# A change to a kernel

A Trainium2 kernel in raw Bass. Each change is traced through the code before it is run; then its result is given, and at the end why.

## The inputs

From the reference program:

~~~python
kernel_name = 'mk_metaformer_d2_conv_nhwc512_r4_a82363'
~~~

The reference program's inputs, by name, type and shape:

~~~text
x: float32 [16, 16, 16, 128]
L0_conv_Wq: float32 [128, 64]
L0_conv_bq: float32 [64]
L0_conv_Wk: float32 [128, 64]
L0_conv_bk: float32 [64]
L0_conv_Wv: float32 [128, 64]
L0_conv_bv: float32 [64]
L0_conv_Wr: float32 [64, 128]
L0_conv_br: float32 [128]
L0_ffn_Wg: float32 [128, 8]
L0_ffn_W1: float32 [8, 128, 512]
L0_ffn_b1: float32 [8, 512]
L0_ffn_W2: float32 [8, 512, 128]
L0_ffn_b2: float32 [8, 128]
L1_conv_kernel: float32 [3, 3, 16, 128]
L1_conv_bias: float32 [128]
L1_ffn_W1: float32 [512, 128]
L1_ffn_b1: float32 [512]
L1_ffn_W2: float32 [512, 512]
L1_ffn_b2: float32 [512]
L1_ffn_W3: float32 [128, 512]
L1_ffn_b3: float32 [128]
~~~

## The kernel

This version passes the check below. Parts that the changes do not touch are left out, as marked.

~~~python
from contextlib import ExitStack
import concourse.bass as bass
from concourse import mybir
F32 = mybir.dt.float32
F16 = mybir.dt.float16
BF16 = mybir.dt.bfloat16
ACT = mybir.ActivationFunctionType
ALU = mybir.AluOpType
AX = mybir.AxisListType
B, HW, C = 16, 16, 128
NPOS = HW * HW
TOK = B * NPOS
TILE = 512
IPT = TILE // NPOS
NT = TOK // TILE
PAIRS = NT // 2
QT = TILE // 128
DIM = 64
NE, HID = 8, 512
MC = HID // 128
TAPS = 9
PAD = HW + 2
STEPS = NPOS - 1
DT = 1.0 / STEPS
# ... lines 25 to 32 left out
GROUPS = NT * NE
SPG = 2
SLOTS = 8 * SPG
SCALE_M = 2.0 ** 8
PRODUCTS = [(layer, m, k) for layer in range(2) for m in range(MC) for k in range(3)]
PER_SLOT = (0, 2, 2, 1, 2, 1, 2, 1, 2, 2, 2, 1, 2, 1, 2, 1)
# ... lines 39 to 45 stand in the diff
S_OUT = S_CONV + 2 * B
CONV_START = 4
CONV_PER_SLOT = (2, 2, 3, 3, 2, 2, 3, 2, 2, 2, 2, 2)
OGB = 4
OG = B // OGB
S_PLAIN = S_OUT + OG
# ... lines 52 to 62 stand in the diff
    with ctx:
        def sb(name, shape, dt=F32):
            return ctx.enter_context(nc.sbuf_tensor(name, shape, dt))
        def sem(name):
            return ctx.enter_context(nc.semaphore(name))
        X = sb("X", [128, TOK])
# ... lines 69 to 71 left out
        D4 = sb("D4", [128, 4, TILE])
        SQ4 = sb("SQ4", [128, 4, TILE])
# ... lines 74 to 81 left out
        V = sb("V", [DIM, 2, TILE])
# ... lines 83 to 120 left out
        NHL = sb("NHL", [128, TOK])
        W1F = NHL[:, :]
        NH = NHL[:, 0:TOK // 2].bitcast(F16)
        NL = NHL[:, TOK // 2:TOK].bitcast(F16)
# ... lines 125 to 130 left out
        CKH, CKL = sb("CKH", [128, TAPS * 128], F16), sb("CKL", [128, TAPS * 128], F16)
# ... lines 132 to 159 left out
        HA, HB = sb("HA", [128, MC, 2, B], F16), sb("HB", [128, MC, 2, B], F16)
# ... lines 161 to 164 left out
        PS = [PSUM[:, i] for i in range(8)]
# ... lines 166 to 177 left out
        pm_n, pm_s, pm_h, pm_g, pm_hi, pm_lo, pm_w, pm_e, pm_x, pm_ln, cv_p = (
            sem("pm_" + k) for k in ("n", "s", "h", "g", "hi", "lo", "w", "e", "x", "ln", "conv"))
# ... lines 180 to 186 left out
        rk_p, rk_r, rk_hi, rk_f, rk_lo = (sem("rk_" + k) for k in ("p", "r", "hi", "f", "lo"))
        rk_u0, rk_ai, rk_uh, rk_u = (sem("rk_" + k) for k in ("u0", "ai", "uh", "u"))
        rk_s, rk_hs, rk_k, rk_yd, rk_y, rk_ys = (sem("rk_" + k) for k in ("s", "hs", "k", "yd", "y", "ys"))
        sp_p, sp_r, sp_hi, sp_f, sp_lo = ([sem(f"sp_{k}{g}") for g in range(3)] for k in ("p", "r", "hi", "f", "lo"))
        def split_count(s, j, lay):
            return 8 * (s - S_PLAIN) + 2 * j + lay
# ... lines 193 to 200 stand in the diff
            return bass.ts(2 * i + par, TILE)
        SMALL = [(WKQ[:, :], wkq), (WV[:, :], wv), (WR[:, :], wr), (BKQ[:, :], bkq),
                 (BV[:, :], bv), (BR[:, :], br), (WG[:, :], wg), (B1[:, :], b1), (B2[:, :], b2),
                 (CB[:, :], cb), (IOTA[:, :], iota), (SELE[:, :, :], sel_e)]
        ODE = [(RB1[:, :], rb1), (RB2[:, :], rb2), (RB3[:, :], rb3), (R1K[:, :], r1), (R2F, r2), (R3F, r3), (R3N, r3n)]
        flat_w, quarters = "p e m n -> p (e m n)", "p (q n) -> p q n"
        def quarter(q):
            parts = [(W1H.rearrange(flat_w), W1L.rearrange(flat_w), W1F, SCALE_M),
# ... lines 209 to 211 left out
                     (CKH[:, :], CKL[:, :], CK[:, :, :].rearrange("p t n -> p (t n)"), SCALE_C)]
            return [(*(a.rearrange(quarters, q=4)[:, bass.ds(q, 1)] for a in p[:3]), p[3]) for p in parts]
        def fused_quarter(q):
            return [(*(a[:, c, bass.ds(q, 1)].rearrange("p k m n -> p k (m n)") for a in (RHU, RLU)),
                     W13F[:, bass.ds(q, 1)], SCALE_U * COEF[c]) for c in range(3)]
# ... lines 217 to 223 left out
        def count(s, j, layer, h):
            return 16 * s + 4 * j + 2 * layer + h + 1
# ... lines 226 to 234 left out
        def moe_round(step, expert, i, late=True):
            def beside(slot):
                if late:
                    expert(i, slot + SLOTS)
                expert(i + 1, slot)
            for r in range(SPG):
                step(SPG * (i + 1) + 1 + r, False, beside, r)
        def moe_tail(step, expert):
            step(S_TAIL, False, lambda slot: expert(GROUPS - 1, slot + SLOTS))
        @block.sync
        def _(sp):
            sp.dma_start(ID[:, :], ident).then_inc(id_in, 16)
            for t in range(NT):
                sp.dma_start(XIN[:, t], x[t * TILE:(t + 1) * TILE, :].rearrange("(q p) c -> p q c", p=128)).then_inc(x_in[t], 16)
# ... lines 249 to 263 left out
            with sp.Fori(1, GROUPS) as g:
                sp.wait_ge(mo_y, PIECES * g)
                sp.dma_start(SC, scores[bass.ds(g, 1), :].partition_broadcast(128)).then_inc(sc_in, 16)
            with sp.Fori(0, OG) as g:
# ... lines 268 to 274 left out
        def _(gp):
# ... lines 276 to 287 left out
            g.tensor_copy(NH, N[:, :]).then_inc(n_hi, 1)
            gp.wait_ge(n_hi, 1)
            for t in range(NT):
                r = g.tensor_tensor(NL[:, bass.ts(t, TILE)], N[:, bass.ts(t, TILE)], NH[:, bass.ts(t, TILE)], ALU.subtract)
# ... lines 292 to 298 left out
            def store(s):
                gp.wait_ge(rk_y, s + 1)
                g.tensor_tensor(YS[:, :, bass.ds(s, 1)], YB[:, :].unsqueeze(2), UNSCALE[:, :].unsqueeze(2), ALU.mult).then_inc(rk_ys, 1)
# ... lines 302 to 304 left out
            def add(i):
                gp.wait_ge(mo_y, PIECES * (i + 1))
                tok = bass.ts(i // NE if isinstance(i, int) else gp.snap(i // NE), TILE)
                g.tensor_tensor(X[:, tok], X[:, tok], TMP, ALU.add).then_inc(mo_x, 1)
            def moe_round(i, late=True):
                s = SPG * (i + 1) + 1
                gelu_low(i + 1, 0)
                base_low(s)
                if late:
                    add(i)
                gelu_low(i + 1, 1)
                store(s)
                gelu_low(i + 1, 2)
                gelu_low(i + 1, 3)
                base_low(s + 1)
                store(s + 1)
# ... lines 321 to 332 left out
            with gp.Fori(0, B) as t:
# ... lines 334 to 340 left out
                g.tensor_tensor(X[:, tok], X[:, tok], TMPC, ALU.add).then_inc(cv_x, 1)
            gp.wait_ge(cv_x, B)
            gp.wait_ge(rk_ys, S_CONV)
            with gp.Fori(0, OG) as i:
                g.tensor_tensor(FIRST_SUM, half_images(X, i, 0), half_images(N, i, 0), ALU.add).then_inc(o_s, 1)
# ... lines 346 to 351 left out
            gp.wait_ge(rk_y, STEPS + 1)
            g.tensor_tensor(YS[:, :, STEPS], YB[:, :], UNSCALE[:, :], ALU.mult).then_inc(rk_ys, 1)
        @block.tensor
        def _(pe):
            mm = nc.tensor.matmul
            def layer_norm(p, beside):
                def mean(t):
                    mm(PS[t][:, :], ONES[:, :], X[:, bass.ts(t, TILE)], start=True, stop=True).then_inc(ln_mean, 1)
                for t in range(NT // 2):
                    mean(t)
                for t in range(NT):
                    pe.wait_ge(ln_sq, NT * p + t + 1)
                    mm(PS[t][:, :], ONES[:, :], SQ4[:, t % 4], start=True, stop=True).then_inc(ln_var, 1)
# ... lines 365 to 387 left out
            def project(i):
                for par in range(2):
                    mm(PS[4 + par][:, :], WKQ[:, :], N[:, tile(i, par)], start=True, stop=True).then_inc(at_pk, 1)
                for par in range(2):
                    mm(PS[6 + par][0:DIM, :], WV[:, :], N[:, tile(i, par)], start=True, stop=True).then_inc(at_pv, 1)
            def attention_round(i, nxt=True):
# ... lines 394 to 413 left out
                for par in range(2):
                    pe.wait_ge(at_ot, 2 * i + par + 1)
                    mm(PB[par][:, :], WR[:, :], OT[:, par], start=True, stop=True).then_inc(at_y, 1)
# ... lines 417 to 420 left out
            with pe.Fori(0, PAIRS - 1) as i:
                attention_round(i)
            attention_round(PAIRS - 1, False)
            def logits(half):
                if half == 0:
                    pe.wait_ge(w_lo, 4)
                    pe.wait_ge(ln_log, NT + NT // 2)
                    for m in range(MC):
                        t = mm(PS[1][:, m:m + 1], R1K[:, bass.ts(m, 128)], RB3[:, :], start=(m == 0), stop=(m == MC - 1))
                    t.then_inc(rk_g0, 1)
                for t in range(NT // 2 * half, NT // 2 * (half + 1)):
                    pe.wait_ge(ln_out, NT + t + 1)
                    for n in range(QT * t, QT * (t + 1)):
                        r = mm(PS[0][:, bass.ts(n, NE)], N[:, bass.ts(n, 128)], WG[:, :], start=True, stop=True)
                if half == 1:
                    r.then_inc(g_l, 1)
            layer_norm(1, logits)
            def turn(half):
                for b in range(B):
                    t = nc.tensor.transpose(PS[4 + b // 4][0:NE, bass.ts(b % 4, 128)], GP[:, 2 * b + half], ID[:, :])
# ... lines 441 to 445 left out
            for e in range(NE):
                t = mm(PS[3][:, bass.ts(e, PT)], SELE[:, e], STC[:, :], start=True, stop=True)
# ... lines 448 to 450 left out
            def down(e):
                pe.wait_ge(pm_lo, e + 1)
                acc = PS[2][:, bass.ts(e, PT)]
                for m in range(MC):
                    c = bass.ts(m, PT)
                    mm(acc, W2H[:, e, m], PGH[:, e % 2, c], start=(m == 0), stop=False)
                    mm(acc, W2L[:, e, m], PGH[:, e % 2, c], start=False, stop=False)
                    t = mm(acc, W2H[:, e, m], PGL[:, e % 2, c], start=False, stop=(m == MC - 1))
                t.then_inc(pm_w, 1)
            for e in range(NE):
                if e >= 2:
                    pe.wait_ge(pm_g, e - 1)
                for m in range(MC):
                    h = PS[e % 2][:, bass.ts(m, PT)]
                    mm(h, W1H[:, e, m], PNH[:, :], start=True, stop=False)
                    mm(h, W1L[:, e, m], PNH[:, :], start=False, stop=False)
                    t = mm(h, W1H[:, e, m], PNL[:, :], start=False, stop=True)
# ... lines 468 to 474 left out
            mm(PA[0][:, 0:PT], ONES[:, :], XP[:, :], start=True, stop=True).then_inc(ln_mean, 1)
            pe.wait_ge(ln_sq, 2 * NT + 1)
            mm(PB[0][:, 0:PT], ONES[:, :], SQ[:, 0, 0:PT], start=True, stop=True).then_inc(ln_var, 1)
            pe.wait_ge(ck_in, 16 * 8)
            pe.wait_ge(pm_ln, 1)
            for n in range(SUB):
                y, x_ = n // 2, n % 2
                t = mm(PA[1][:, 0:B], CK[:, 3 * (y + 1) + x_ + 1], corners(PMO[:, :])[:, :, y, x_],
# ... lines 483 to 485 left out
            mm(PA[0][:, 0:B], ONES[:, :], X1[:, :], start=True, stop=True).then_inc(ln_mean, 1)
            pe.wait_ge(ln_sq, 2 * NT + 2)
            mm(PB[0][:, 0:B], ONES[:, :], SQ[:, 0, 0:B], start=True, stop=True).then_inc(ln_var, 1)
            pe.wait_ge(rk_y, 1)
            for m in range(MC):
                t = mm(PS[3][:, bass.ts(m, B)], R1K[:, bass.ts(m, 128)], Y[:, :], start=(m == 0), stop=(m == MC - 1))
# ... lines 492 to 494 left out
            def inject(lay, ident, what, start):
                for h in range(2):
                    mm(PP[lay][h][:, 0:W], ident[:, :], what[:, 2 * h:2 * h + 2], start=start, stop=False)
            def layer(s, j, lay, hi, lo, src):
                out = PP[1 - lay]
                def low(ks, ms):
                    for m in ms:
                        for k in ks:
                            mm(out[m // 2][:, 2 * B * (m % 2):2 * B * (m % 2) + B], lo[:, k, m], src[:, k, 0],
                               start=False, stop=False)
                def high(ks, ms, stop):
                    for m in ms:
                        for k in ks:
                            t = mm(out[m // 2][:, bass.ts(m % 2, 2 * B)], hi[:, k, m], src[:, k], start=False,
                                   stop=(stop and m % 2 == 1 and k == 3))
                    return t
                pe.wait_ge(rk_hi, count(s, j, lay, 0))
                low((0, 1), range(MC))
                pe.wait_ge(rk_hi, count(s, j, lay, 1))
                low((2, 3), (0, 1))
                low((2,), (2,))
                pe.wait_ge(rk_lo, count(s, j, lay, 0))
                high((0, 1), (0, 1, 2), False)
                high((0,), (3,), False)
                pe.wait_ge(rk_lo, count(s, j, lay, 1))
# ... lines 520 to 523 left out
                high((2, 3), (2, 3), True).then_inc(rk_p, 1)
            def state_high():
                for k in range(MC):
                    mm(PK[:, 0:2 * B], RH3[:, k], HSS[:, k], start=(k == 0), stop=False)
            def state_low():
# ... lines 529 to 536 stand in the diff
                    if lay == 0:
# ... lines 538 to 544 stand in the diff
                            pe.wait_ge(mo_hi, MC * g + m + 1)
                        if k == 2:
                            pe.wait_ge(mo_lo, MC * g + m + 1)
# ... lines 548 to 554 stand in the diff
                    elif stop:
                        t.then_inc(mo_acc, 1)
            def keep_clock():
                mm(PS[7][:, :], CKH[:, 0:128], CKL[:, 0:TILE], start=True, stop=True)
            def statistics(t, slot):
                if 4 <= slot < 11 or slot == SLOTS - 1:
                    keep_clock()
                if slot < 4:
                    r = mm(PS[5][:, bass.ts(slot, 128)], ONES[:, :], X[:, bass.ds(t * TILE + 128 * slot, 128)],
                           start=True, stop=True)
                    if slot == 3:
                        r.then_inc(st_mean, 1)
                q = slot - 11
                if 0 <= q < 4:
                    if q == 0:
                        pe.wait_ge(st_sq, t + 1)
                    r = mm(PS[6][:, bass.ts(q, 128)], ONES[:, :], SQ[:, 0, bass.ts(q, 128)], start=True, stop=True)
                    if q == 3:
                        r.then_inc(st_var, 1)
            def conv(t, slot):
                if slot < CONV_START:
                    keep_clock()
                c = slot - CONV_START
                begin = sum(CONV_PER_SLOT[:max(c, 0)])
                for n in range(begin, begin + CONV_PER_SLOT[c]) if c >= 0 else ():
                    k, tap = n // TAPS, n % TAPS
                    dy, dx = tap // 3, tap % 3
                    if n == 0:
                        pe.wait_ge(cn_h, t + 1)
                    if k == 2 and tap == 0:
                        pe.wait_ge(cn_l, t + 1)
                    r = mm(PS[5][:, 0:NPOS], (CKL if k == 1 else CKH)[:, bass.ts(tap, 128)],
                           (NPL if k == 2 else NPH)[:, dy:dy + HW, dx:dx + HW], start=(n == 0), stop=(n == 3 * TAPS - 1))
                    if n == 3 * TAPS - 1:
                        r.then_inc(cv_p2, 1)
            def step(s, first, beside=lambda slot: None, r=0):
                for j in range(4):
                    if j or not first:
                        pe.wait_ge(rk_s, 4 * s + j)
                    inject(1, IDV, CI[:, 3], True)
                    beside(8 * r + 2 * j)
                    layer(s, j, 0, RH2, RL2, HA)
                    if j == 1 and not first:
                        pe.wait_ge(rk_hs, s)
                        state_high()
                    if j == 2 and not first:
                        state_low()
                    beside(8 * r + 2 * j + 1)
                    if j < 3:
                        pe.wait_ge(rk_u, 4 * s + j + 1)
                        inject(0, IDU, CI[:, COEF_OF[j]], True)
                        inject(0, IDU, UI, False)
                    else:
                        pe.wait_ge(rk_ai, s + 2)
                        pe.wait_ge(rk_u, 4 * s + 4)
                        inject(0, IDU, AI, True)
                        inject(0, IDU, UT, False)
                    layer(s, j, 1, RHU[:, COEF_OF[j]], RLU[:, COEF_OF[j]], HB)
            pe.wait_ge(rk_ai, 1)
            for h in range(2):
                mm(PP[0][h][:, 0:W], IDU[:, :], AI[:, 2 * h:2 * h + 2], start=True, stop=True).then_inc(rk_p, 1)
            pe.wait_ge(n_lo, 1)
            pe.wait_ge(g_sc, 8)
            step(0, True)
            moe_round(step, expert, -1, late=False)
            with pe.Fori(0, GROUPS - 1) as i:
                moe_round(step, expert, i)
            moe_tail(step, expert)
            pe.wait_ge(mo_x, GROUPS)
            with pe.Fori(0, NT) as t:
                for r in range(2):
                    step(S_STAT + 2 * t + r, False, lambda slot, t=t: statistics(t, slot), r)
            pe.wait_ge(np_zero, 2)
            with pe.Fori(0, B) as t:
                for r in range(2):
                    step(S_CONV + 2 * t + r, False, lambda slot, t=t: conv(t, slot), r)
# ... lines 631 to 636 left out
                    r = nc.tensor.transpose(PS[5][:, bass.ts(q, 128)], FIRST_SUM[:, q], ID[:, :])
                    if q == OGB - 1:
                        r.then_inc(o_tr, 1)
                if slot == 7:
                    pe.wait_ge(o_c, i + 1)
# ... lines 642 to 675 stand in the diff
                        state_high()
                    if j == 2:
                        state_low()
                    if j < 3:
                        pe.wait_ge(rk_u, 4 * s + j + 1)
                        split_inject(0, IDU, CI[:, COEF_OF[j]], True)
                        split_inject(0, IDU, UI, False)
                    else:
                        pe.wait_ge(rk_ai, s + 2)
                        pe.wait_ge(rk_u, 4 * s + 4)
                        split_inject(0, IDU, AI, True)
                        split_inject(0, IDU, UT, False)
                    split_layer(s, j, 1, RHU[:, COEF_OF[j]], RLU[:, COEF_OF[j]], HB, False)
            split_step(S_PLAIN, True)
            with pe.Fori(S_PLAIN + 1, STEPS) as s:
                split_step(s, False)
            pe.wait_ge(rk_hs, STEPS)
# ... lines 693 to 700 left out
        def _(act):
# ... lines 702 to 714 left out
            with act.Fori(0, PAIRS) as i:
                for par in range(2):
                    act.wait_ge(x_tr, 2 * i + par + 1)
                    nc.scalar.copy(X[:, tile(i, par)], PA[par][:, :]).then_inc(x_c, 1)
# ... lines 719 to 758 left out
            with act.Fori(0, PAIRS - 1) as i:
# ... lines 760 to 764 left out
            def turned(k, half):
                dst = ST[:, bass.ts(k, 4 * NPOS)].rearrange("e (b h n) -> e b h n", b=4, h=2)[:, :, half]
# ... lines 767 to 794 left out
            def expert(g, slot):
                first = isinstance(g, int) and g == 0
                if slot in ACT_ORDER:
                    m, full = ACT_ORDER[slot]
                    if full:
                        if m >= 2:
                            act.wait_ge(mo_lo, MC * g + m - 1)
                    else:
                        act.wait_ge(mo_h, MC * g + m + 1)
                        if m == 0:
                            act.wait_ge(b1e, g + 1)
                            if not first:
                                act.wait_ge(mo_acc, g)
                    A(GF[:, m % 2] if full else GH[:, m], PS[5 + m % 2][:, :], ACT.Gelu,
                      bias=B1E[:, m:m + 1], scale=1.0 / SCALE_M).then_inc(mo_f if full else mo_hi, 1)
            def statistics(t, slot):
                if slot == 10:
                    act.wait_ge(st_dev, t + 1)
                    A(SQ[:, 0], DD[:, bass.ts(t, TILE)], ACT.Square).then_inc(st_sq, 1)
                if slot == 14:
                    act.wait_ge(st_var, t + 1)
                    nc.scalar.copy(LV[:, bass.ts(t, TILE)], PS[6][:, :]).then_inc(cn_v, 1)
            def conv(t, slot):
                if slot == 0:
                    A(SD[:, 0, 0:NPOS], LV[:, bass.ts(t, NPOS)], ACT.Exp, scale=-0.5).then_inc(cn_s, 1)
                if slot == 3:
                    act.wait_ge(cn_f, t + 1)
                    nc.scalar.copy(inside(NPH), inside(NPF)).then_inc(cn_h, 1)
                if slot == SLOTS - 1:
                    act.wait_ge(cv_p2, t + 1)
                    A(TMPC, PS[5][:, 0:NPOS], ACT.Identity, bias=CB[:, :], scale=1.0 / SCALE_C).then_inc(cv_y, 1)
            def step(s, first, beside=lambda slot: None, r=0):
                for j in range(4):
                    for lay, hi, scale in ((0, HA, SCALE_U), (1, HB, SCALE_V)):
                        for h in range(2):
                            act.wait_ge(rk_r, count(s, j, lay, h))
                            src, full = (PSUM[:, 2 * lay + h, c:c + 2 * B].rearrange("p (m b) -> p m b", m=2) for c in (SUM, FULL))
                            A(hi[:, 2 * h:2 * h + 2, 0], src, ACT.Tanh, scale=1.0 / scale).then_inc(rk_hi, 1)
                            A(full, src, ACT.Tanh, scale=1.0 / scale).then_inc(rk_f, 1)
                        beside(8 * r + 2 * j + lay)
# ... lines 835 to 857 left out
            def split_step(s, opening):
                for j in range(4):
                    for lay, hi, scale in ((0, HA, SCALE_U), (1, HB, SCALE_V)):
                        if opening and j == 0 and lay == 0:
                            for h in range(2):
                                act.wait_ge(rk_r, count(s, j, lay, h))
                                src, full = (PSUM[:, h, c:c + 2 * B].rearrange("p (m b) -> p m b", m=2) for c in (SUM, FULL))
                                A(hi[:, 2 * h:2 * h + 2, 0], src, ACT.Tanh, scale=1.0 / scale).then_inc(rk_hi, 1)
                                A(full, src, ACT.Tanh, scale=1.0 / scale).then_inc(rk_f, 1)
                            continue
                        for g, ms in enumerate(SPLIT):
                            act.wait_ge((sp_r if g else sp_p)[g], split_count(s, j, lay))
                            sl = slice(ms[0], ms[-1] + 1)
                            A(hi[:, sl, 0], SPLIT_SUM[lay][:, sl], ACT.Tanh, scale=1.0 / scale).then_inc(sp_hi[g], 1)
                            A(SPLIT_FULL[lay][:, sl], SPLIT_SUM[lay][:, sl], ACT.Tanh, scale=1.0 / scale).then_inc(sp_f[g], 1)
# ... lines 873 to 879 left out
        def _(dve):
            v = nc.vector
            TT, TS, STT = v.tensor_tensor, v.tensor_scalar, v.scalar_tensor_tensor
            def layer_norm(p):
                for i in range(NT // 4):
                    for k in range(4):
                        dve.wait_ge(ln_mean, NT * p + 4 * i + k + 1)
                        TT(D4[:, k], X[:, bass.ts(4 * i + k, TILE)], PS[4 * i + k][:, :], ALU.subtract).then_inc(ln_dev, 1)
                    for k in range(4):
                        dve.wait_ge(ln_sd, NT * p + 4 * i + k + 1)
                        TT(N[:, bass.ts(4 * i + k, TILE)], D4[:, k], SQ4[:, k], ALU.mult).then_inc(ln_out, 1)
# ... lines 891 to 897 left out
            def maxima(i, which):
                src, done, at_m = ((KQ, at_kq, at_mk), (V, at_v, at_mv))[which]
                for par in range(2):
                    dve.wait_ge(done, 2 * i + par + 1)
                    v.tensor_reduce(NM[:, par, bass.ts(which, IPT)], src[0:DIM, par].rearrange("p (b n) -> p b n", b=IPT),
                                    AX.X, ALU.max, negate=True).then_inc(at_m, 1)
# ... lines 904 to 923 left out
            def residual(i):
                for par in range(2):
                    dve.wait_ge(at_y, 2 * i + par + 1)
                    STT(X[:, tile(i, par)], PB[par][:, :], BR[:, :], X[:, tile(i, par)], ALU.add, ALU.add).then_inc(at_x, 1)
# ... lines 928 to 984 left out
            link(v.tensor_reduce(GR[:, 0], LOGITS, AX.X, ALU.max))
            link(TT(GA[:, :, :], LOGITS, wide(0), ALU.subtract))
            dve.wait_ge(g_e, 1)
            link(v.tensor_reduce(GR[:, 1], GP[:, :, :], AX.X, ALU.add))
            link(v.reciprocal(GR[:, 1], GR[:, 1]))
            link(TT(GP[:, :, :], GP[:, :, :], wide(1), ALU.mult))
            link(v.tensor_reduce(GR[:, 2], GP[:, :, :], AX.X, ALU.max))
            link(TT(GA[:, :, :], GP[:, :, :], wide(2), ALU.is_lt))
            link(STT(GA[:, :, :], GA[:, :, :], float(NE), IO, ALU.mult, ALU.add))
            link(v.tensor_reduce(GR[:, 3], GA[:, :, :], AX.X, ALU.min))
            link(TT(GO[:, :, :], IO, wide(3), ALU.is_equal))
            link(STT(GQ[:, :, :], GO[:, :, :], -2.0, GP[:, :, :], ALU.mult, ALU.add))
            link(v.tensor_reduce(GR[:, 4], GQ[:, :, :], AX.X, ALU.max))
            link(TT(GA[:, :, :], GQ[:, :, :], wide(4), ALU.is_lt))
            link(STT(GA[:, :, :], GA[:, :, :], float(NE), IO, ALU.mult, ALU.add))
            link(v.tensor_reduce(GR[:, 5], GA[:, :, :], AX.X, ALU.min))
            link(TT(GQ[:, :, :], IO, wide(5), ALU.is_equal))
            link(TT(GO[:, :, :], GO[:, :, :], GQ[:, :, :], ALU.add))
            link(STT(GR[:, 6], GR[:, 2], 1e-6, GR[:, 4], ALU.add, ALU.add))
# ... lines 1004 to 1021 left out
            TT(PACC, PS[2][:, :].rearrange("p (e n) -> p e n", e=NE), B2[:, :].unsqueeze(2).to_broadcast([128, NE, PT]),
               ALU.add).then_inc(pm_e, 1)
# ... lines 1024 to 1027 left out
            v.tensor_reduce(PMO[:, :], PACC.rearrange("p e n -> p n e"), AX.X, ALU.add).then_inc(pm_e, 1)
            dve.wait_ge(pm_e, 3)
            TT(corners(XP[:, :]), corner(X[:, :]), corners(PMO[:, :]), ALU.add).then_inc(pm_x, 1)
            for n, (width, src, out) in enumerate(((PT, XP, PMO), (B, X1, Y))):
# ... lines 1032 to 1036 left out
                if n == 0:
                    dve.wait_ge(cv_p, 1)
                    STT(X1[:, :], PA[1][:, 0:B], CB[:, :], corners(XP[:, :])[:, :, 0, 0], ALU.add, ALU.add).then_inc(pm_x, 1)
# ... lines 1040 to 1042 left out
            TT(US[:, :].rearrange("p (m b) -> p m b", m=MC), PS[3][:, 0:MC * B].rearrange("p (m b) -> p m b", m=MC),
               RB1[:, :].unsqueeze(2).to_broadcast([128, MC, B]), ALU.add).then_inc(rk_us, 1)
# ... lines 1045 to 1059 left out
            def expert(g, slot):
                last = isinstance(g, int) and g == GROUPS - 1
                if slot == BIAS_SLOT and not last:
                    dve.wait_ge(mo_f, MC * g + MC)
                    v.tensor_copy(B1E[:, :], B1[:, bass.ts((g + 1) % NE, MC)]).then_inc(b1e, 1)
                h = slot - ACC_SLOT
                if 0 <= h < PIECES:
                    if h == 0:
# ... lines 1068 to 1074 stand in the diff
                    dve.wait_ge(mo_x, g + 1)
                    v.tensor_copy(B2E[:, :], B2[:, bass.ds((g + 1) % NE, 1)]).then_inc(b2e, 1)
            def statistics(t, slot):
                if slot in (3, 4, 7, 9):
                    q = (3, 4, 7, 9).index(slot)
                    if q == 0:
                        dve.wait_ge(st_mean, t + 1)
                    tok = bass.ds(t * TILE + 128 * q, 128)
                    r = TT(DD[:, tok], X[:, tok], PS[5][:, bass.ts(q, 128)], ALU.subtract)
                    if q == 3:
                        r.then_inc(st_dev, 1)
            def conv(t, slot):
                if slot in (1, 2):
                    q = slot - 1
                    if q == 0:
                        dve.wait_ge(cn_s, t + 1)
                    y = 8 * q
                    src = [a.rearrange("p (y x) -> p y x", y=8) for a in
                           (DD[:, bass.ds(t * NPOS + 128 * q, 128)], SD[:, 0, bass.ts(q, 128)])]
                    r = TT(NPF[:, 1 + y:9 + y, 1:HW + 1], src[0], src[1], ALU.mult)
                    if q == 1:
                        r.then_inc(cn_f, 1)
            def summed_low():
                TT(quad(HSS[:, :, 1]), quad(SF), quad(HSS[:, :, 0]), ALU.subtract).then_inc(rk_hs, 1)
            def state(s):
                dve.wait_ge(rk_k, s)
                dve.wait_ge(rk_ys, s)
                STT(YB[:, :], PS[4][:, 0:B], RB3D[:, :], YB[:, :], ALU.add, ALU.add).then_inc(rk_yd, 1)
# ... lines 1103 to 1111 stand in the diff
                            v.tensor_reduce(bank[:, SUM:SUM + 2 * B].rearrange("p (m b) -> p m b", m=2),
                                            bank[:, 0:4 * B].rearrange("p (m c b) -> p m b c", m=2, c=2),
                                            AX.X, ALU.add).then_inc(rk_r, 1)
                        if lay == 0 and j == 0 and not first:
                            dve.wait_ge(rk_s, 4 * s)
                            summed_low()
                        for h in range(2):
                            dve.wait_ge(rk_f, count(s, j, lay, h))
                            full = PSUM[:, 2 * lay + h, FULL:FULL + 2 * B].rearrange("p (m b) -> p m b", m=2)
                            sl = slice(2 * h, 2 * h + 2)
                            TT(hi[:, sl, 1], full, hi[:, sl, 0], ALU.subtract).then_inc(rk_lo, 1)
                        if lay == 0:
                            if j == 0:
                                TS(quad(UI[:, :, 0]), quad(BOTH), 1.0 / SCALE_U, None, ALU.mult).then_inc(rk_uh, 1)
                                STT(two(VS[:, :]), BOTH, -1.0 / 3.0 / SCALE_U, two(CW[:, :, :].rearrange("p m b -> p (m b)")), ALU.mult, ALU.add)
# ... lines 1127 to 1129 left out
                            elif j == 1:
                                dve.wait_ge(rk_u, 4 * s + 1)
                                STT(two(VS[:, :]), BOTH, 1.0 / 3.0 / SCALE_U, two(VS[:, :]), ALU.mult, ALU.add).then_inc(rk_u, 1)
                            elif j == 2:
                                dve.wait_ge(rk_u, 4 * s + 2)
                                STT(quad(AI[:, :, 0]), quad(BOTH), 2.0 / 3.0 / SCALE_U, quad(VS[:, :]), ALU.mult, ALU.add)
                                STT(two(VS[:, :]), BOTH, 2.0 / 3.0 / SCALE_U, two(VS[:, :]), ALU.mult, ALU.add).then_inc(rk_u, 1)
# ... lines 1137 to 1141 left out
                        else:
                            if j == 2 and not first:
# ... lines 1144 to 1146 left out
                            elif j < 3:
                                dve.wait_ge(rk_s, 4 * s + j)
                                STT(two(FS[:, :]), FULLB, 2.0, two(FS[:, :]), ALU.mult, ALU.add).then_inc(rk_s, 1)
                            else:
                                dve.wait_ge(rk_s, 4 * s + 3)
                                TT(quad(HSS[:, :, 0]), quad(FULLB), quad(FS[:, :]), ALU.add)
                                TT(two(SF), FULLB, two(FS[:, :]), ALU.add).then_inc(rk_s, 1)
                            if j == 2 and not first:
# ... lines 1155 to 1170 stand in the diff
                def rows(a):
                    return a.rearrange("p (m b) -> p m b", m=MC)
                for j in range(4):
                    for lay, hi in ((0, HA), (1, HB)):
                        old = opening and j == 0 and lay == 0
                        form, sums = (quad, quad(BOTH)) if old else (lambda a: a if len(a.shape) == 3 else rows(a), SPLIT_SUM[0])
                        full = SPLIT_FULL[lay]
                        if old:
                            for h in range(2):
                                bank = PSUM[:, h]
                                dve.wait_ge(rk_p, count(s, j, lay, h))
                                v.tensor_reduce(bank[:, SUM:SUM + 2 * B].rearrange("p (m b) -> p m b", m=2),
                                                bank[:, 0:4 * B].rearrange("p (m c b) -> p m b c", m=2, c=2),
                                                AX.X, ALU.add).then_inc(rk_r, 1)
                            for h in range(2):
                                dve.wait_ge(rk_f, count(s, j, lay, h))
                                sl = slice(2 * h, 2 * h + 2)
# ... lines 1188 to 1197 stand in the diff
                                TT(hi[:, sl, 1], full[:, sl], hi[:, sl, 0], ALU.subtract).then_inc(sp_lo[g], 1)
                        if lay == 0:
                            third = 1.0 / 3.0 / SCALE_U
                            if j == 0:
                                TS(form(UI[:, :, 0]), sums, 1.0 / SCALE_U, None, ALU.mult).then_inc(rk_uh, 1)
                                STT(form(VS[:, :]), sums, -third, form(CW[:, :, :].rearrange("p m b -> p (m b)")), ALU.mult, ALU.add)
                                dve.wait_ge(rk_uh, 2 * s + 1)
                                STT(form(UI[:, :, 1]), sums, 1.0 / SCALE_U, form(UI[:, :, 0]), ALU.mult, ALU.subtract).then_inc(rk_u, 1)
                            elif j == 1:
                                dve.wait_ge(rk_u, 4 * s + 1)
                                STT(rows(VS[:, :]), sums, third, rows(VS[:, :]), ALU.mult, ALU.add).then_inc(rk_u, 1)
                            elif j == 2:
                                dve.wait_ge(rk_u, 4 * s + 2)
                                STT(AI[:, :, 0], sums, 2 * third, rows(VS[:, :]), ALU.mult, ALU.add)
                                STT(rows(VS[:, :]), sums, 2 * third, rows(VS[:, :]), ALU.mult, ALU.add).then_inc(rk_u, 1)
# ... lines 1213 to 1216 left out
                        else:
# ... lines 1218 to 1223 left out
                            elif j < 3:
                                dve.wait_ge(rk_s, 4 * s + j)
                                STT(rows(FS[:, :]), full, 2.0, rows(FS[:, :]), ALU.mult, ALU.add).then_inc(rk_s, 1)
                            else:
                                dve.wait_ge(rk_s, 4 * s + 3)
                                TT(HSS[:, :, 0], full, rows(FS[:, :]), ALU.add)
                                TT(rows(SF), full, rows(FS[:, :]), ALU.add).then_inc(rk_s, 1)
# ... lines 1231 to 1238 stand in the diff
            state_end(STEPS)
            dve.wait_ge(cv_x, B)
            dve.wait_ge(rk_ys, STEPS + 1)
            for i in range(OG):
                TT(second_sum(i), half_images(X, i, 1), half_images(N, i, 1), ALU.add).then_inc(o_s, 1)
def kernel(**inputs):
# ... lines 1245 to 1252 left out
    arrays = {
# ... lines 1254 to 1269 left out
        "ident": np.eye(128, dtype=np.float32),
# ... lines 1271 to 1275 left out
    for name, a in arrays.items():
        feed[f"in_{name}"] = t(a)
        args.append(nc.dram_tensor(f"in_{name}", a.shape, mybir.dt.from_np(a.dtype), kind="ExternalInput").ap())
    args.append(nc.dram_tensor("out", (TOK, C), F32, kind="ExternalOutput").ap())
    scores = nc.dram_tensor("scores", (GROUPS, TILE), F32).ap()
# ... lines 1281 to 1283 left out
~~~

## The check

Each version is built for the chip and then run in the instruction-level simulator with its race detector on. The run must end, and the outputs must be finite and agree with the reference within bounds. A version can fail by a data race, a semaphore race, a deadlock, NaN or inf, wrong values, a read of memory that it has not written, or a refusal by the build. The simulator fills memory that was never written with NaN and refuses most reads of bytes that still belong to an earlier tile.

## Change 1, to the kernel above

~~~diff
--- before.py
+++ after.py
@@ -39,7 +39,9 @@
 PE_ORDER = [PRODUCTS[sum(PER_SLOT[:n]):sum(PER_SLOT[:n + 1])] for n in range(SLOTS)]
 ACT_ORDER = {2: (0, False), 3: (0, True), 4: (1, False), 5: (1, True), 6: (2, False), 7: (2, True), 8: (3, False),
              9: (3, True)}
-BIAS_SLOT, ACC_SLOT, PIECES, SCALE_SLOT = 12, SLOTS + 1, 4, SLOTS + 7
+BIAS_SLOT, ACC_SLOT, PIECES, SCALE_SLOT = 11, SLOTS + 1, 3, SLOTS + 9
+PIECE_AT = (0, 176, 344, TILE)
+EDGE = 11
 S_TAIL = 1 + SPG * GROUPS
 S_STAT = S_TAIL + 1
 S_CONV = S_STAT + 2 * NT
@@ -52,11 +54,12 @@
 SCALE_C = 2.0 ** 8
 SUB = 4
 PT = SUB * B
-SPREAD = 344
-SPLIT = ((0, 1), (2,), (3,))
+SPREAD, OFFSET = 336, 176
+SPLIT = ((0,), (1, 2), (3,))
+SPLIT_OF = (0, 1, 1, 2)
 SPLIT_ORDER = [(w[0], int(w[1]), int(w[2])) for w in (
-    "L00 L10 L01 L11 L02 L12 L03 h00 h10 h01 L20 L21 l00 l10 H02 H12 h11 h20 h21 L30 L31 l01 l11 l20 l21 H22 L22 h30 h31 "
-    "l30 l31 H32 L32 L13 H03 H13 L23 H23 L33 H33").split()]
+    "L03 L01 h00 L02 L00 h10 h20 L12 L20 H01 L11 l00 L21 L31 H02 L22 L30 H11 H12 L10 H21 H22 l20 L32 H31 H32 l30 h30 "
+    "l10 L33 L23 H13 L13 H23 H33 H03").split()]
 def build(nc, scores, x, wkq, wv, wr, bkq, bv, br, wg, w1, b1, w2, b2, ck, cb, r1, r2, r3, r3n, rb1, rb2, rb3, ident,
           iota, sel_e, out):
     ctx = ExitStack()
@@ -193,8 +196,8 @@
         def spread(lay, column):
             flat = PSUM[:, 5 * lay:5 * lay + 3].rearrange("p k n -> p (k n)")[:, column:column + MC * SPREAD]
             return flat.rearrange("p (m x) -> p m x", m=MC)[:, :, 0:B]
-        SPLIT_SUM, SPLIT_FULL = (tuple(spread(lay, c) for lay in range(2)) for c in (0, 2 * B))
-        PAIRED = tuple({2: PS[5 * lay + 1][:, 0:2 * B], 3: PS[5 * lay + 2][:, 4 * B:6 * B]} for lay in range(2))
+        SPLIT_SUM, SPLIT_FULL = (tuple(spread(lay, OFFSET + c) for lay in range(2)) for c in (0, B))
+        PAIRED = tuple((PS[5 * lay + 1][:, 2 * B:6 * B], PS[5 * lay + 2][:, 0:2 * B]) for lay in range(2))
         o_s, o_tr, o_c, o_out = (sem("o_" + k) for k in ("s", "tr", "c", "out"))
         block = ctx.enter_context(nc.Block())
         def tile(i, par):
@@ -529,8 +532,13 @@
                 for k in range(MC):
                     t = mm(PK[:, 0:B], RL3[:, k], HSS[:, k, 0], start=False, stop=(k == MC - 1))
                 t.then_inc(rk_k, 1)
+            at = [0, 0]
             def expert(g, slot):
                 first = isinstance(g, int) and g == 0
+                if slot == 0:
+                    mm(PS[6][:, :], CKH[:, 0:128], CKL[:, 0:TILE], start=True, stop=True)
+                    at[0] = (g % NE) * MC if isinstance(g, int) else pe.snap((g % NE) * MC)
+                    at[1] = g // NE if isinstance(g, int) else pe.snap(g // NE)
                 if slot == SLOTS // 2 and not first:
                     pe.wait_ge(mo_y, PIECES * g)
                 for lay, m, k in PE_ORDER[slot] if slot < SLOTS else ():
@@ -538,7 +546,7 @@
                         if k == 0 and m >= 2:
                             pe.wait_ge(mo_f, MC * g + m - 1)
                         w = (W1L if k == 1 else W1H)
-                        v = (NL if k == 2 else NH)[:, bass.ts(g // NE, TILE)]
+                        v = (NL if k == 2 else NH)[:, bass.ts(at[1], TILE)]
                         out, start, stop = PS[5 + m % 2], k == 0, k == 2
                     else:
                         if k == 0:
@@ -548,7 +556,7 @@
                         w = (W2L if k == 1 else W2H)
                         v = (GL if k == 2 else GH)[:, m]
                         out, start, stop = PS[7], m == 0 and k == 0, m == MC - 1 and k == 2
-                    w = w.rearrange("p e m n -> p (e m) n")[:, bass.ds((g % NE) * MC + m, 1)].squeeze(1)
+                    w = w.rearrange("p e m n -> p (e m) n")[:, bass.ds(at[0] + m, 1)].squeeze(1)
                     t = mm(out[:, :], w, v, start=start, stop=stop)
                     if k == 2 and lay == 0:
                         t.then_inc(mo_h, 1)
@@ -642,34 +650,41 @@
             with pe.Fori(0, OG) as i:
                 step(S_OUT + i, False, lambda slot, i=i: give(i, slot))
             def split_inject(lay, ident, what, start):
-                mm(SPLIT_SUM[lay][:, 0:2], ident[:, :], what[:, 0:2, 0], start=start, stop=False)
-                mm(SPLIT_SUM[lay][:, 0:2], ident[:, :], what[:, 0:2, 1], start=False, stop=False)
-                for m in (2, 3):
-                    mm(PAIRED[lay][m], ident[:, :], what[:, m], start=start, stop=False)
+                for half in range(2):
+                    mm(SPLIT_SUM[lay][:, 0], ident[:, :], what[:, 0, half], start=start and half == 0, stop=False)
+                mm(PAIRED[lay][0], ident[:, :], what[:, 1:3], start=start, stop=False)
+                mm(PAIRED[lay][1], ident[:, :], what[:, 3], start=start, stop=False)
+            def warm():
+                mm(PS[3][:, :], CKH[:, 0:128], CKL[:, 0:TILE], start=True, stop=True)
             def split_layer(s, j, lay, hi, lo, src, opening):
                 waited = set()
                 for i, (kind, k, m) in enumerate(SPLIT_ORDER):
-                    low_half = kind in "lH"
-                    group = (0, 0, 1, 2)[k]
+                    low_half, group = kind in "lH", k // 2 if opening else SPLIT_OF[k]
                     if (low_half, group) not in waited:
                         waited.add((low_half, group))
                         if opening:
-                            pe.wait_ge(rk_lo if low_half else rk_hi, count(s, j, lay, k // 2))
+                            pe.wait_ge(rk_lo if low_half else rk_hi, count(s, j, lay, group))
                         else:
                             pe.wait_ge((sp_lo if low_half else sp_hi)[group], split_count(s, j, lay))
-                    out = SPLIT_SUM[1 - lay][:, m] if m < 2 else PAIRED[1 - lay][m]
-                    ends = m > 0 and all(m != b for _, _, b in SPLIT_ORDER[i + 1:])
+                    ends = all(SPLIT_OF[m] != SPLIT_OF[b] for _, _, b in SPLIT_ORDER[i + 1:])
+                    if m == 0:
+                        out = SPLIT_SUM[1 - lay][:, 0]
+                    elif m == 3:
+                        out = PAIRED[1 - lay][1]
+                    else:
+                        out = PAIRED[1 - lay][0][:, bass.ts(m - 1, 2 * B)]
                     if kind == "H":
                         t = mm(out, hi[:, k, m], src[:, k], start=False, stop=ends)
                     else:
                         t = mm(out[:, 0:B], (lo if kind == "L" else hi)[:, k, m], src[:, k, 1 if kind == "l" else 0],
                                start=False, stop=ends)
                     if ends:
-                        t.then_inc(sp_p[m - 1], 1)
+                        t.then_inc(sp_p[SPLIT_OF[m]], 1)
             def split_step(s, opening):
                 for j in range(4):
                     pe.wait_ge(rk_s, 4 * s + j)
                     split_inject(1, IDV, CI[:, 3], True)
+                    warm()
                     split_layer(s, j, 0, RH2, RL2, HA, opening and j == 0)
                     if j == 1:
                         pe.wait_ge(rk_hs, s)
@@ -1068,7 +1083,7 @@
                         dve.wait_ge(b2e, g + 1)
                         dve.wait_ge(mo_acc, g + 1)
                         dve.wait_ge(sc_in, 16 * g + 16)
-                    c = bass.ts(h, TILE // PIECES)
+                    c = slice(PIECE_AT[h], PIECE_AT[h + 1])
                     STT(TMP[:, c], PS[7][:, c], B2E[:, :], SC[:, c], ALU.add, ALU.mult).then_inc(mo_y, 1)
                 if slot == SCALE_SLOT and not last:
                     dve.wait_ge(mo_y, PIECES * (g + 1))
@@ -1103,9 +1118,11 @@
             def state_end(s):
                 dve.wait_ge(rk_yd, s)
                 TT(YB[:, :], PS[4][:, B:2 * B], YB[:, :], ALU.add).then_inc(rk_y, 1)
-            def step(s, first, beside=lambda slot: None, r=0):
+            def step(s, first, beside=lambda slot: None, r=0, layers=range(8)):
                 for j in range(4):
                     for lay, hi in ((0, HA), (1, HB)):
+                        if 2 * j + lay not in layers:
+                            continue
                         for h in range(2):
                             bank = PSUM[:, 2 * lay + h]
                             dve.wait_ge(rk_p, count(s, j, lay, h))
@@ -1155,16 +1172,27 @@
                                 state_end(s)
                         beside(8 * r + 2 * j + lay)
             step(0, True)
-            moe_round(step, expert, -1, late=False)
-            with dve.Fori(0, GROUPS - 1) as i:
-                moe_round(step, expert, i)
+            def part(s, beside, begin, end):
+                for r in range(2):
+                    inside_step = range(max(begin - 8 * r, 0), min(end - 8 * r, 8))
+                    if len(inside_step):
+                        step(s + r, False, beside, r, inside_step)
+            def rounds(start, count, beside):
+                part(start, beside(0, True), 0, EDGE)
+                with dve.Fori(0, count - 1) as i:
+                    part(start + 2 * i, beside(i, False), EDGE, SLOTS)
+                    part(start + 2 * (i + 1), beside(i + 1, False), 0, EDGE)
+                part(start + 2 * (count - 1), beside(count - 1, False), EDGE, SLOTS)
+            def experts_beside(g, opening):
+                def beside(slot):
+                    if slot < EDGE and not opening:
+                        expert(g - 1, slot + SLOTS)
+                    expert(g, slot)
+                return beside
+            rounds(1, GROUPS, experts_beside)
             moe_tail(step, expert)
-            with dve.Fori(0, NT) as t:
-                for r in range(2):
-                    step(S_STAT + 2 * t + r, False, lambda slot, t=t: statistics(t, slot), r)
-            with dve.Fori(0, B) as t:
-                for r in range(2):
-                    step(S_CONV + 2 * t + r, False, lambda slot, t=t: conv(t, slot), r)
+            rounds(S_STAT, NT, lambda t, opening: lambda slot: statistics(t, slot))
+            rounds(S_CONV, B, lambda t, opening: lambda slot: conv(t, slot))
             with dve.Fori(S_OUT, S_PLAIN) as s:
                 step(s, False)
             def split_step(s, opening):
@@ -1188,10 +1216,12 @@
                                 TT(hi[:, sl, 1], PSUM[:, h, FULL:FULL + 2 * B].rearrange("p (m b) -> p m b", m=2), hi[:, sl, 0],
                                    ALU.subtract).then_inc(rk_lo, 1)
                         else:
-                            for m in (2, 3):
-                                dve.wait_ge(sp_p[m - 1], split_count(s, j, lay))
-                                v.tensor_reduce(SPLIT_SUM[lay][:, m], PAIRED[lay][m].rearrange("p (c b) -> p b c", c=2),
-                                                AX.X, ALU.add).then_inc(sp_r[m - 1], 1)
+                            for g in (1, 2):
+                                ms = SPLIT[g]
+                                dve.wait_ge(sp_p[g], split_count(s, j, lay))
+                                v.tensor_reduce(SPLIT_SUM[lay][:, ms[0]:ms[-1] + 1],
+                                                PAIRED[lay][g - 1].rearrange("p (m c b) -> p m b c", m=len(ms), c=2),
+                                                AX.X, ALU.add).then_inc(sp_r[g], 1)
                             for g, ms in enumerate(SPLIT):
                                 dve.wait_ge(sp_f[g], split_count(s, j, lay))
                                 sl = slice(ms[0], ms[-1] + 1)
@@ -1231,8 +1261,9 @@
                             if j == 2:
                                 state_end(s)
             split_step(S_PLAIN, True)
-            with dve.Fori(S_PLAIN + 1, STEPS) as s:
-                split_step(s, False)
+            with dve.Fori(0, (STEPS - S_PLAIN - 1) // 8) as n:
+                for r in range(8):
+                    split_step(S_PLAIN + 1 + 8 * n + r, False)
             dve.wait_ge(rk_s, 4 * STEPS)
             summed_low()
             state(STEPS)
~~~

### Trace

1. The hunks in order:
 - Constants: BIAS_SLOT 11, PIECES 3, SCALE_SLOT 25, PIECE_AT, EDGE 11.
 - SPREAD 336, OFFSET 176, SPLIT, SPLIT_OF, a new SPLIT_ORDER.
 - SPLIT_SUM, SPLIT_FULL and PAIRED are placed anew in banks 0-2 and 5-7.
 - TensorE `expert`: an extra matmul into PS[6] at slot 0, and snapped indices `at`.
 - `split_inject`, `warm` (writes PS[3]) and `split_layer` (sp_p, sp_hi, sp_lo).
 - VectorE piece slices on PS[7], SC, TMP; `step` gains `layers`.
 - VectorE `part`/`rounds` replace three loops.
 - VectorE reductions over PAIRED (sp_p, sp_r).
 - VectorE split loop unrolled by 8.

2. Pieces. Slices are 0:176, 176:344, 344:512, so all 512 columns are covered. They run at h = 0, 1, 2, slots 17, 18, 19, giving 3 increments of mo_y per group. The waits `PIECES * g` and `PIECES * (i + 1)` use the symbol. TensorE's slot 8 waits `mo_y, PIECES * g` before PS[7] is restarted. The sum of PER_SLOT over slots 0-7 is 11, so product 12, the first of layer 1, falls in slot 8 after that wait. Could TMP be overwritten early? h == 0 waits `b2e, g + 1`, and b2e follows `dve.wait_ge(mo_x, g + 1)`; that closes it.

3. Slots moved. BIAS_SLOT 11 waits mo_f 4g+4. ScalarE issues its last full Gelu at slot 9, and needs only mo_lo for m=1 and layer work of slots up to 9. GpSimd reaches `gelu_low(i + 1, 1)` after `add(i)`, which needs pieces from slots 17-19, already past. `store(s)` needs rk_y s+1, raised at slot 5 (j=2, lay=1). Nothing there needs VectorE beyond slot 11. SCALE_SLOT 25 waits mo_x g+1 from `add(g)`, which sits before `store`; B2E is needed next at slot 33. No cycle.

4. `rounds(1, 64, experts_beside)`. `part(1, ..., 0, 11)` gives r=0 range(0,8) and r=1 range(0,3): slots 0-10. The second kind gives r=0 range(11,8), empty, and r=1 range(3,8): slots 11-15. Trip i=0: step 2 slots 11-15, step 3 whole, step 4 slots 8-10. Trip i=62: step 126 slots 11-15, then 127 and the start of 128. The tail finishes step 128, then `moe_tail` runs 129. Every (s, j, lay) occurs once, in order.

5. Is any late call lost? With slot < EDGE, `expert(g - 1, slot + SLOTS)` covers 16-26, which includes 17-19 and 25. Slots 27-31 did nothing. Group 63's slot 11 is passed as the integer 63, so `last` suppresses it. Its pieces come from `moe_tail`, whose slots are 16-23. The parameter `count` shadows only inside `rounds`; `step` resolves the outer function. Statistics run 130-145 with 8 tiles and convolution 146-177 with 16; the same split reproduces both.

6. TensorE `expert`, slot 0. Could PS[6] still be read by ScalarE for m=3 of the previous group? The last product of that group waits `mo_lo, MC * g + m + 1` with m=3. mo_lo is raised by GpSimd's `gelu_low`, whose body is left out; it forms the low part from the full Gelu. The printed m=0 and m=1 products restart PS[5] and PS[6] with no mo_f wait, so they already need exactly this chain. The new write sits after the same wait. The m=1 product then restarts the bank with start=True on the same queue; the Trainium skill's PSUM page says that clears the whole bank's bits, so the extra data does not survive.

7. CKH and CKL at step 1: are they written? They form the last entry of `parts` in `quarter(q)`, and `pe.wait_ge(w_lo, 4)` in `logits` precedes. Columns 0:512 need two quarters of 288. The increment's own line is left out, but W1L read by the same loop depends on it too.

8. `at`. Slot 0 of group i+1 sets both values before any product. Calls with slot+16 have no products. at[0] is at most 28, plus m gives 31, inside 32. The value goes through `snap`, taken again each trip.

9. Split layout, B=16. Flat sum columns are 176, 512, 848, 1184: bank 0, bank 1 column 0, bank 1 column 336, bank 2 column 160. Full is 16 further on. The last slice is 192:1536, exactly three banks. PAIRED is bank 1 32:96 and bank 2 0:32; it touches no sum (0:16, 336:352, 160:176) and no full (16:32, 352:368, 176:192). Each SPLIT group owns one bank.

10. SPLIT_ORDER. L has all 16 (k,m). h has k=0-3 for m=0, and l has k=0, 2, 3, 1. H has m=1, 2, 3 for each k: 12. The total is 36, none missing or doubled. H gives 32 columns over both halves, and h plus l cover m=0. Ends: H32 closes group 1, l10 group 0, H03 group 2, so each sp_p gets one increment per layer. First reads: L03 waits sp_hi[0], h10 sp_hi[1], L31 sp_hi[2]; H01 sp_lo[0], H11 sp_lo[1], H31 sp_lo[2]. In the opening layer `k // 2` matches the two halves of rk_hi and rk_lo.

11. Region m=1 has no `stop` of its own. The Trainium skill says `last_mm` has no observable effect, and in the version before, m=0 ended likewise. Inject: half 0 starts bank 0, half 1 adds; `what[:, 1:3]` is 64 wide against 64, `what[:, 3]` 32 against 32. One start per bank per round, so no group's bits are cleared by another.

12. Bank collisions. After l10 TensorE writes only m=3, in bank 2 (or 7), while ScalarE works in bank 0 (or 5). VectorE reduces bank 1 after H32, and ScalarE enters it only at sp_r[1]. VectorE's full reads wait sp_f[g]. The next injects follow rk_u or rk_s, raised after those reads. ScalarE overwriting HA[:,0] after sp_p[0] is safe: that matmul comes after all HA readers, and matmuls complete in program order.

13. The reduction: 64 columns as (m=2, c=2, b=16) reduced to [P,2,16]; m=1 gives [P,1,16]. One PSUM input, fp32 output: legal.

14. `warm` writes PS[3]. Its last old reader is VectorE's lay 1 work in step 181; `pe.wait_ge(rk_s, 4 * s + j)` precedes and rk_s follows the FULLB reads. Could SF, whose declaration is left out, live there? The old `step` injects into bank 3 right after the same rk_s wait while `summed_low` reads SF, so it would already collide. The split path uses banks 0-2, 5-7 and PS[4].

15. Unroll: (255-182-1)//8 = 9, and 9 x 8 = 72 steps, 183 to 254, matching TensorE's `Fori(S_PLAIN + 1, STEPS)`. Remainder zero. split_count at (182,0,1) is 1 and at (183,0,0) is 8, matching one increment per layer.

16. Weighing: no fault is found. The riskiest new access is the slot-0 write of PS[6], closed by the mo_lo wait of the preceding m=3, k=2 product; next is `warm` on PS[3], closed by rk_s. The residual doubt is in unprinted lines. The forecast is that the version passes.

Verdict before the run: it passes the check (chance of passing: 85 in 100).

### Result

The version passed the check. It also gave the right result on a Trainium2 chip.

## Why change 1 passed

A near version failed with a data race:

~~~text
RaceCondition: Single-core race (core 0)
READ(HA) without proper synchronization with prior op WRITE(HA) which is Activation instruction #6583, but this READ is only synchronized with Activation instructions through #6581.
Prior Instruction I-7272 : ACT Activation wait:S[rk_r]>=2914 out=[dt.float16@HA_set+64:[[128, 128], [32, 2], [1, 16]]] in=[dt.float32@PSUM_set+576:[[4096, 128], [1, 32]], 0, 0.0000152587890625, 0] func=ActivationFunctionType.Tanh  update:S[rk_hi]++1
[cut]
~~~

From that version to this one:

~~~diff
--- before.py
+++ after.py
@@ -660,11 +660,11 @@
                 waited = set()
                 for i, (kind, k, m) in enumerate(SPLIT_ORDER):
-                    low_half = kind in "lH"
-                    if (low_half, SPLIT_OF[k]) not in waited:
-                        waited.add((low_half, SPLIT_OF[k]))
+                    low_half, group = kind in "lH", k // 2 if opening else SPLIT_OF[k]
+                    if (low_half, group) not in waited:
+                        waited.add((low_half, group))
                         if opening:
-                            pe.wait_ge(rk_lo if low_half else rk_hi, count(s, j, lay, k // 2))
+                            pe.wait_ge(rk_lo if low_half else rk_hi, count(s, j, lay, group))
                         else:
-                            pe.wait_ge((sp_lo if low_half else sp_hi)[SPLIT_OF[k]], split_count(s, j, lay))
+                            pe.wait_ge((sp_lo if low_half else sp_hi)[group], split_count(s, j, lay))
                     ends = all(SPLIT_OF[m] != SPLIT_OF[b] for _, _, b in SPLIT_ORDER[i + 1:])
                     if m == 0:
~~~

The easiest place to break is the opening layer of `split_step(S_PLAIN, True)`. There HA is still produced in halves: ScalarE raises `rk_hi` once for k = 0, 1 and once for k = 2, 3. `SPLIT_OF = (0, 1, 1, 2)` groups k = 1 with k = 2, across that boundary.

The near version keyed `waited` by `SPLIT_OF[k]` but waited on `count(s, j, lay, k // 2)`. In `SPLIT_ORDER`, `h10` enters key 1 and waits for half 0. The next product, `h20`, finds key 1 present, waits for nothing and reads HA at k = 2. The first wait for half 1 comes only at `L31`.

The message fits: its write waits `rk_r` >= 2914 = 16·182 + 2, which is half 1 of step 182, j = 0, lay 0. The output starts at HA+64 elements, which is k = 2, since one k holds 2·16 elements, and its `[32, 2]` covers k = 2 and 3. The message names no reading instruction, so `h20` is the likely one.

The passing line `group = k // 2 if opening else SPLIT_OF[k]` makes key and count agree, so `h20` waits for half 1. The `rk_lo` waits had the same flaw at `H21` and are cured likewise. The rule comes from the code: a wait remembered under a key covers no increment later than the one awaited for it. The message confirms that the read was unordered.

The trace in hindsight. Step 10 closed the place of the near failure with "In the opening layer `k // 2` matches the two halves", but did not say that the key in `waited` must use the same grouping, nor follow `h10` then `h20`. Step 16 ranked the PS[6] write and `warm` as riskier. Steps 4 and 15, on the split loops and the 72 unrolled steps, recount correctly. Steps 6, 7 and 14 leaned on left-out lines (the body of `gelu_low`, the `w_lo` increment, the declaration of SF); the passing run shows no fault there in the simulator, and the chip run gave the right result.

To carry over. When waits are skipped through a set of groups already awaited, check that the set's key and the awaited count use the same grouping, above all in an opening pass whose producer still signals in the old grouping.
